# A change to a kernel

A Trainium2 kernel in Tile for eight cores. Each change is traced through the code before it is run; then its result is given, and at the end why.

## The inputs

From the reference program:

~~~python
kernel_name = 'mk_adj_preln_d2_adj_64_eb52b3'
_drawn_inputs = setup_float32
def setup_float32(seed: int = 0):
    np.random.seed(seed)
    _w = jnp.asarray
    def _rec_inputs():
        import jax
        import jax.numpy as jnp
        _gk = jax.random.key(0)
        x = -0.006082 + 1.001 * jax.random.normal(jax.random.fold_in(_gk, 1), (128, 128, 64), jnp.float32)
        _a = jax.random.bernoulli(jax.random.fold_in(_gk, 2), 0.0625, (128, 128, 128))
        _a = jnp.logical_or(_a, jnp.swapaxes(_a, -1, -2))
        _a = jnp.logical_or(_a, jnp.eye(128, dtype=bool))
        _af = _a.astype(jnp.float32)
        _af = _af * jax.random.uniform(jax.random.fold_in(_gk, 3), (128, 128, 128), jnp.float32, 0.05, 4.42607)
        adj = _af
        return x, adj
    x, adj = _rec_inputs()
    def _L0_gnn_setup():
        import jax, jax.numpy as jnp
        import numpy as np
        key = jax.random.key(0)
        ks = jax.random.split(key, 6)
        B, N, F, H, O = (2, 512, 64, 192, 64)
        x = jax.random.normal(ks[0], (B, N, F), dtype=jnp.float32)
        adj = jax.random.normal(ks[1], (B, N, N), dtype=jnp.float32)
        W1 = jax.random.normal(ks[2], (2 * F, H), dtype=jnp.float32) * (1.0 / np.sqrt(2 * F))
        b1 = jax.random.normal(ks[3], (H,), dtype=jnp.float32) * 0.02
        W2 = jax.random.normal(ks[4], (H, O), dtype=jnp.float32) * (1.0 / np.sqrt(H))
        b2 = jax.random.normal(ks[5], (O,), dtype=jnp.float32) * 0.02
        return {'x': x, 'adj': adj, 'W1': W1, 'b1': b1, 'W2': W2, 'b2': b2}
    _L0_gnn_all = _L0_gnn_setup()
    _L0_gnn_in = {k: v for k, v in _L0_gnn_all.items() if k in ('W1', 'b1', 'W2', 'b2', )}
    del _L0_gnn_all
    def _L1_gnn_setup():
        import jax, jax.numpy as jnp
        import numpy as np
        B, N, F_IN, F_OUT = (32, 2048, 64, 64)
        key = jax.random.key(0)
        k1, k2, k3 = jax.random.split(key, 3)
        vertices = jax.random.normal(k1, (B, N, F_IN), dtype=jnp.float32)
        g_mat = jax.random.uniform(k2, (B, N, N), dtype=jnp.float32)
        W = jax.random.normal(k3, (F_OUT, F_IN), dtype=jnp.float32) * (1.0 / np.sqrt(F_IN))
        return {'vertices': vertices, 'g_mat': g_mat, 'W': W}
    _L1_gnn_all = _L1_gnn_setup()
    _L1_gnn_in = {k: v for k, v in _L1_gnn_all.items() if k in ('W', )}
    del _L1_gnn_all
    return {
        "x": x,
        "adj": adj,
        "L0_gnn_W1": _L0_gnn_in["W1"],
        "L0_gnn_b1": _L0_gnn_in["b1"],
        "L0_gnn_W2": _L0_gnn_in["W2"],
        "L0_gnn_b2": _L0_gnn_in["b2"],
        "L1_gnn_W": _L1_gnn_in["W"],
    }
def setup_float32(seed=0):
    import zlib
    import numpy as np
    out = dict(_drawn_inputs(seed))
    spreads = {}
    factors = {}
    for name, (base, spread) in spreads.items():
        noise = np.random.default_rng([zlib.crc32(name.encode()), seed]).standard_normal(out[name].shape)
        drawn = base * np.exp(spread * noise) if base else spread * noise
        out[name] = jnp.asarray(drawn.astype(out[name].dtype))
    for name, factor in factors.items():
        out[name] = (out[name] * factor).astype(out[name].dtype)
    return out
def setup_inputs():
    return {k: jnp.asarray(v).astype(jnp.bfloat16) for k, v in setup_float32(0).items()}
~~~

## The kernel

This version passes the check below. Lines that stand in the diff are not repeated here, as marked.

~~~python
from contextlib import ExitStack
import concourse.bass as bass
from concourse import mybir
from concourse.masks import make_identity, make_upper_triangular
BF = mybir.dt.bfloat16
# ... lines 6 to 16 stand in the diff
def kernel(tc, ins, outs):
# ... lines 18 to 221 stand in the diff
~~~

## The check

Each version is built for the chip and then run in the instruction-level simulator with its race detector on. The run must end, and the outputs must be finite and agree with the reference within bounds. A version can fail by a data race, a semaphore race, a deadlock, NaN or inf, wrong values, a read of memory that it has not written, or a refusal by the build. The simulator fills memory that was never written with NaN and refuses most reads of bytes that still belong to an earlier tile. Tile gives a tile its slot at its first write; tiles of one tag take their slots in the order in which the code first writes them, while other ready work may be reordered; a deadlock over slots is found when the kernel is built.

## Change 1, to the kernel above

~~~diff
--- before.py
+++ after.py
@@ -6,11 +6,16 @@
 F32 = mybir.dt.float32
 ALU = mybir.AluOpType
 ACTF = mybir.ActivationFunctionType
+ENG = mybir.EngineType
 NG = 16
+NP = 8
 F = 64
 H = 192
-T0 = 34
-CHUNK = 8
+T0 = 19
+EB = 128
+NON = 512.0
+GROUPS = [[0], [1, 2], [3, 4], [5, 6], [7]]
+CHUNKS = [("A", 0, 8), ("B", 0, 8), ("X", 0, 8), ("A", 8, 8), ("B", 8, 8), ("X", 8, 8), ("L", 16, 3), ("X", 16, 3)]
 def input_shard_spec():
     s = ("core_a", "core_b", "hbm")
     return {"x": (s, None, None), "adj": (s, None, None)}
@@ -18,204 +23,504 @@
     nc = tc.nc
     x, adj, out = ins["x"], ins["adj"], outs[0]
     w1, b1, w2, b2, wl1 = (ins[k] for k in ("L0_gnn_W1", "L0_gnn_b1", "L0_gnn_W2", "L0_gnn_b2", "L1_gnn_W"))
+    mm = nc.tensor.matmul
+    kw = dict(skip_group_check=True)
+    act = nc.scalar.activation
+    dve, pool = nc.vector, nc.gpsimd
     with ExitStack() as es:
         cst = es.enter_context(tc.sbuf_pool(name="cst", bufs=1))
         wk = es.enter_context(tc.sbuf_pool(name="wk", bufs=2))
+        wk3 = es.enter_context(tc.sbuf_pool(name="wk3", bufs=3))
         ev = es.enter_context(tc.sbuf_pool(name="ev", bufs=3))
         pg = es.enter_context(tc.psum_pool(name="pg", bufs=2))
         pa = es.enter_context(tc.psum_pool(name="pa", bufs=2))
         pm = es.enter_context(tc.psum_pool(name="pm", bufs=2))
-        X = [cst.tile([128, 4, F], BF, name=f"X{q}") for q in range(4)]
-        A = [cst.tile([128, 4, 128], BF, name=f"A{q}") for q in range(4)]
-        for q in range(4):
-            (nc.scalar if q < 2 else nc.sync).dma_start(out=A[q][:], in_=adj[4 * q : 4 * q + 4].rearrange("g j k -> j g k"))
-            nc.sync.dma_start(out=X[q][:], in_=x[4 * q : 4 * q + 4].rearrange("g j f -> j g f"))
-        ident = cst.tile([128, 128], BF, name="ident")
-        make_identity(nc, ident[:])
-        tri = cst.tile([128, 128], BF, name="tri")
-        make_upper_triangular(nc, tri[:])
-        RC = cst.tile([128, 512], BF, name="RC")
-        nc.vector.memset(RC[:], 0.0)
-        W1a = cst.tile([128, H], BF, name="W1a")
-        W1b = cst.tile([128, H], BF, name="W1b")
+        A = cst.tile([128, NG, 128], BF, name="A")
+        X = cst.tile([128, NG, F], BF, name="X")
+        W1 = cst.tile([128, 2, H], BF, name="W1")
         W2t = cst.tile([128, F], BF, name="W2t")
-        W2s = cst.tile([64, F], BF, name="W2s")
         W2bd = cst.tile([128, 128], BF, name="W2bd")
         Wn = cst.tile([128, 128], BF, name="Wn")
         b2r = cst.tile([128, 2, F], BF, name="b2r")
         b1c = cst.tile([128, 2], BF, name="b1c")
-        nc.vector.memset(W2bd[:], 0.0)
-        nc.vector.memset(Wn[:], 0.0)
-        for p in (0, 64):
-            nc.gpsimd.dma_start(out=W1a[p : p + 64, :], in_=w1[0:64, :])
-            nc.gpsimd.dma_start(out=W1b[p : p + 64, :], in_=w1[64:128, :])
-            nc.gpsimd.dma_start(out=RC[p : p + 64, 3 * p : 3 * p + H], in_=w1[64:128, :])
-            nc.gpsimd.dma_start(out=W2bd[p : p + 64, p : p + 64], in_=w2[128:192, :])
-            nc.gpsimd.dma_start(out=Wn[p : p + 64, p : p + 64], in_=wl1[:, :])
-            nc.gpsimd.dma_start(out=b1c[p : p + 64, 1:2], in_=b1[128:192].unsqueeze(1))
-            nc.gpsimd.dma_start(out=b2r[:, p // 64, :], in_=b2[:].unsqueeze(0).broadcast_to([128, F]))
-        nc.gpsimd.dma_start(out=W2t[:], in_=w2[0:128, :])
-        nc.gpsimd.dma_start(out=W2s[:], in_=w2[128:192, :])
-        nc.gpsimd.dma_start(out=b1c[:, 0:1], in_=b1[0:128].unsqueeze(1))
+        RC = cst.tile([128, 384], BF, name="RC")
+        RA = cst.tile([128, 384], BF, name="RA")
+        VC = cst.tile([128, 128], BF, name="VC")
+        ident = cst.tile([128, 128], BF, name="ident")
+        tri = cst.tile([128, 128], BF, name="tri")
+        stri = cst.tile([128, 128], BF, name="stri")
+        trb = cst.tile([128, 128], BF, name="trb")
+        iot = cst.tile([128, EB], F32, name="iot")
+        iob = cst.tile([128, EB], F32, name="iob")
         b1f = cst.tile([128, 2], F32, name="b1f")
-        nc.vector.tensor_copy(b1f[:], b1c[:])
         epsc = cst.tile([128, 1], F32, name="epsc")
-        nc.vector.memset(epsc[:], 1e-5)
+        c512 = cst.tile([128, 1], F32, name="c512")
         o128 = cst.tile([128, 128], BF, name="o128")
-        nc.vector.memset(o128[:], 1.0 / 128.0)
         one = cst.tile([128, 1], BF, name="one")
-        nc.vector.memset(one[:], 1.0)
-        LA = cst.tile([128, 384], BF, name="LA")
-        nc.vector.memset(LA[:], 0.0)
-        for p in (0, 64):
-            nc.vector.tensor_tensor(LA[p : p + 64, 2 * p : 2 * p + 128], W1a[p : p + 64, 0:128], W1b[p : p + 64, 0:128], op=ALU.add)
-            nc.vector.tensor_tensor(LA[p : p + 64, 256 + p : 320 + p], W1a[p : p + 64, 128:192], W1b[p : p + 64, 128:192], op=ALU.add)
-        pw = pm.tile([128, 256], BF, name="pw", tag="mp")
-        nc.tensor.transpose(pw[:, 0:128], W1b[:, 0:128], ident[:])
-        nc.tensor.transpose(pw[0:64, 128:256], W1b[:, 128:192], ident[:])
+        S1 = cst.tile([128, H], BF, name="S1")
         W1bT = cst.tile([128, 256], BF, name="W1bT")
-        nc.vector.tensor_copy(W1bT[:, 0:128], pw[:, 0:128])
-        nc.vector.tensor_copy(W1bT[0:64, 128:256], pw[0:64, 128:256])
-        pv = pm.tile([128, F], F32, name="pv", tag="mp")
-        nc.tensor.matmul(pv[:], lhsT=W1bT[:, 0:128], rhs=W2t[:], start=True, stop=False)
-        nc.tensor.matmul(pv[:], lhsT=W1bT[0:64, 128:256], rhs=W2s[:], start=False, stop=True)
-        for p in (0, 64):
-            nc.vector.tensor_scalar(RC[p : p + 64, 384 + p : 448 + p], pv[p : p + 64, :], -1.0, None, op0=ALU.mult)
-        pwt = pm.tile([128, 128], BF, name="pwt", tag="mp")
-        nc.tensor.transpose(pwt[:], Wn[:], ident[:])
         WTbd = cst.tile([128, 128], BF, name="WTbd")
-        nc.vector.tensor_copy(WTbd[:], pwt[:])
-        adjT = [cst.tile([128, 512], BF, name=f"adjT{q}") for q in range(4)]
-        mkT = [cst.tile([128, 512], BF, name=f"mkT{q}") for q in range(4)]
-        rk = [cst.tile([128, 512], BF, name=f"rk{q}") for q in range(4)]
-        ne = [cst.tile([128, 4], F32, name=f"ne{q}") for q in range(4)]
-        hn = [cst.tile([128, 4, F], BF, name=f"hn{q}") for q in range(4)]
-        G = {}
+        XR = cst.tile([128, NG, F], F32, name="XR")
+        adjT = cst.tile([128, NG * 128], BF, name="adjT")
+        RK = cst.tile([128, NG * 128], BF, name="RK")
+        mks = cst.tile([128, NG * 128], BF, name="mks")
+        ne = cst.tile([128, NG], F32, name="ne")
+        offs = cst.tile([128, 2, NG], F32, name="offs")
+        E8 = [cst.tile([128, 8, 2, F], BF, name=f"E8_{p}") for p in range(NP)]
+        def adj_load(eng, a, b):
+            eng.dma_start(out=A[:, a:b, :], in_=adj[a:b].rearrange("g j k -> j g k"))
+        def x_load(eng, a, b):
+            eng.dma_start(out=X[:, a:b, :], in_=x[a:b].rearrange("g j f -> j g f"))
+        def gcols(g, n=1):
+            return slice(g * 128, (g + n) * 128)
         def layernorm_stats(xin, n, tag):
             st = wk.tile([128, n, 6], F32, name=f"st{tag}")
             mv = wk.tile([128, n, 2], F32, name=f"mv{tag}")
             for g in range(n):
-                nc.vector.bn_stats(out=st[:, g, :], in_=xin[:, g, :])
-                nc.vector.bn_aggr(out=mv[:, g, :], in_=st[:, g, :])
-            sd = wk.tile([128, n], F32, name=f"sd{tag}")
-            nc.scalar.activation(sd[:], mv[:, :, 1], ACTF.Sqrt, bias=epsc[:])
+                dve.bn_stats(out=st[:, g, :], in_=xin[:, g, :])
+                dve.bn_aggr(out=mv[:, g, :], in_=st[:, g, :])
             rs = wk.tile([128, n], F32, name=f"rs{tag}")
-            nc.vector.reciprocal(rs[:], sd[:])
+            act(rs[:], mv[:, :, 1], ACTF.Sqrt, bias=epsc[:])
+            dve.reciprocal(rs[:], rs[:])
             return mv, rs
-        def quad_prep(q):
-            pt = pm.tile([128, 512], BF, name="pt", tag="mp")
-            for g in range(4):
-                nc.tensor.transpose(pt[:, g * 128 : (g + 1) * 128], A[q][:, g, :], ident[:])
-            nc.scalar.activation(adjT[q][:], pt[:], ACTF.Copy)
-            nc.vector.tensor_scalar(mkT[q][:], adjT[q][:], 0.0, None, op0=ALU.is_gt)
-            pr = pm.tile([128, 512], F32, name="pr", tag="mp")
-            nc.tensor.matmul(pr[:], lhsT=tri[:], rhs=mkT[q][:], start=True, stop=True)
-            nc.vector.tensor_tensor(rk[q][:], pr[:], mkT[q][:], op=ALU.mult)
-            pd = pm.tile([128, 4], F32, name="pd", tag="mp")
-            for g in range(4):
-                nc.tensor.matmul(pd[:, g : g + 1], lhsT=mkT[q][:, g * 128 : (g + 1) * 128], rhs=one[:], start=(g == 0), stop=True, skip_group_check=True)
-            nc.vector.tensor_scalar(ne[q][:], pd[:], float(T0), float(-T0), op0=ALU.min, op1=ALU.add)
-            mv, rs = layernorm_stats(X[q], 4, "a")
-            xm = wk.tile([128, 4, F], F32, name="xm")
-            nc.gpsimd.tensor_tensor(xm[:], X[q][:], mv[:, :, 0:1].broadcast_to([128, 4, F]), op=ALU.subtract)
-            nc.gpsimd.tensor_tensor(hn[q][:], xm[:], rs[:].unsqueeze(2).broadcast_to([128, 4, F]), op=ALU.mult)
-        def quad_slots(q):
-            G[q] = wk.tile([128, T0, 512], BF, name="G")
-            for t in range(T0):
-                nc.vector.tensor_scalar(G[q][:, t, :], rk[q][:], float(t + 1), None, op0=ALU.is_equal)
-        def pair_prep(p):
-            q, o = p // 2, (p % 2) * 2
+        def ranks(grp):
+            g0, n = 2 * grp[0], 2 * len(grp)
+            c = gcols(g0, n)
+            yield "P"
+            pt = pm.tile([128, n * 128], BF, name="pt", tag="mp")
+            for g in range(n):
+                nc.tensor.transpose(pt[:, gcols(g)], A[:, g0 + g, :], ident[:])
+            yield "E"
+            act(adjT[:, c], pt[:], ACTF.Copy)
+            mk = wk.tile([128, n * 128], BF, name="mk")
+            dve.tensor_scalar(mk[:], adjT[:, c], 0.0, None, op0=ALU.is_gt)
+            yield "P"
+            pr = pm.tile([128, n * 128], F32, name="pr", tag="mp")
+            mm(pr[:], lhsT=trb[:], rhs=mk[:], start=True, stop=True)
+            yield "E"
+            act(RK[:, c], pr[:], ACTF.Identity, bias=c512[:])
+            dve.tensor_scalar(mks[:, c], RK[:, c], float(T0), None, op0=ALU.is_lt)
+            yield "P"
+            pd = pm.tile([128, 4 * n], F32, name="pd", tag="mp")
+            for g in range(n):
+                mm(pd[:, g : g + 1], lhsT=mk[:, gcols(g)], rhs=one[:], start=(g == 0), stop=True, **kw)
+            yield "E"
+            dve.tensor_scalar(ne[:, g0 : g0 + n], pd[:, 0:n], float(T0), float(-T0), op0=ALU.min, op1=ALU.add)
+            ov = wk.tile([128, n], BF, name="ov")
+            dve.tensor_scalar(ov[:], pd[:, 0:n], float(-T0), 0.0, op0=ALU.add, op1=ALU.max)
+            yield "P"
+            mm(pd[:, 2 * n : 3 * n], lhsT=stri[:], rhs=ov[:], start=False, stop=True, **kw)
+            mm(pd[:, 3 * n : 4 * n], lhsT=tri[:], rhs=ov[:], start=False, stop=True, **kw)
+            yield "E"
+            act(offs[:, :, g0 : g0 + n], pd[:, 2 * n : 4 * n].rearrange("p (a n) -> p a n", a=2), ACTF.Copy)
+        def overflow_edges(grp, lohi, res, pfx=""):
+            g0, n = 2 * grp[0], 2 * len(grp)
+            pl = cst if pfx else wk
+            yield "P"
+            pk = pm.tile([128, n * 128], BF, name="pk", tag="mp")
+            for g in range(n):
+                nc.tensor.transpose(pk[:, gcols(g)], RK[:, gcols(g0 + g)], ident[:])
+            yield "E"
+            rko = pl.tile([128, n, 128], BF, name=pfx + "rko")
+            jl = pl.tile([128, n, EB], BF, name=pfx + "jl")
+            J = pl.tile([128, n, EB], BF, name=pfx + "J")
+            for g in range(n):
+                lo, hi = lohi[:, 0, g0 + g : g0 + g + 1], lohi[:, 1, g0 + g : g0 + g + 1]
+                act(rko[:, g, :], pk[:, gcols(g)], ACTF.Identity, bias=lo)
+                pool.tensor_scalar(jl[:, g, :], iot[:], lo, None, op0=ALU.is_ge)
+                pool.tensor_scalar(J[:, g, :], iot[:], hi, None, op0=ALU.is_ge)
+            pool.tensor_tensor(J[:], J[:], jl[:], op=ALU.subtract)
+            yield "E"
+            yield "E"
+            yield "P"
+            pj = pm.tile([128, n * 128], BF, name="pj", tag="mp")
+            for g in range(n):
+                nc.tensor.transpose(pj[:, gcols(g)], J[:, g, :], ident[:])
+            yield "E"
+            JT = pl.tile([128, n, 128], BF, name=pfx + "JT")
+            act(JT[:].rearrange("p g j -> p (g j)"), pj[:], ACTF.Copy, scale=-1.0)
+            yield "P"
+            pq = pm.tile([128, n, EB], F32, name="pq", tag="mp")
+            for g in range(n):
+                mm(pq[:, g, :], lhsT=rko[:, g, :], rhs=J[:, g, :], start=True, stop=True, **kw)
+            yield "E"
+            K = pl.tile([128, n, EB], BF, name=pfx + "K")
+            dve.tensor_tensor(K[:], pq[:], iob[:].unsqueeze(1).broadcast_to([128, n, EB]), op=ALU.is_equal)
+            for i, p in enumerate(grp):
+                res[p] = (J, JT, K, 2 * i)
+        def nodes(p, res, pfx=""):
+            pl = cst if pfx else wk
+            yield "E"
+            xin = X[:, 2 * p : 2 * p + 2, :]
+            mv, rs = layernorm_stats(xin, 2, pfx + "a")
+            hn = wk.tile([128, 2, F], BF, name=pfx + "hn")
+            for g in range(2):
+                dve.tensor_scalar(hn[:, g, :], xin[:, g, :], mv[:, g, 0:1], rs[:, g : g + 1], op0=ALU.subtract, op1=ALU.mult)
+            if not pfx:
+                pool.tensor_copy(XR[:, 2 * p : 2 * p + 2, :], xin)
+            yield "P"
             ph = pm.tile([128, 128], BF, name="ph", tag="mp")
-            nc.tensor.transpose(ph[:], hn[q][:, o : o + 2, :].rearrange("p g f -> p (g f)"), ident[:])
-            hT = wk.tile([128, 128], BF, name="hT")
-            nc.vector.tensor_scalar(hT[:], ph[:], 0.0, None, op0=ALU.max)
-            pc = pm.tile([128, 512], F32, name="pc", tag="mp")
-            nc.tensor.matmul(pc[:], lhsT=hT[:], rhs=RC[:], start=True, stop=False, skip_group_check=True)
-            nc.tensor.matmul(pc[:, 384:512], lhsT=o128[:], rhs=b2r[:].rearrange("p a f -> p (a f)"), start=False, stop=True, skip_group_check=True)
-            C = wk.tile([128, 512], BF, name="C")
-            nc.scalar.activation(C[:], pc[:], ACTF.Copy)
+            nc.tensor.transpose(ph[:], hn[:].rearrange("p g f -> p (g f)"), ident[:])
+            yield "E"
+            hT = pl.tile([128, 128], BF, name=pfx + "hT")
+            dve.tensor_scalar(hT[:], ph[:], 0.0, None, op0=ALU.max)
+            yield "P"
+            pc = pm.tile([128, 384], F32, name="pc", tag="mp")
+            mm(pc[:], lhsT=hT[:], rhs=RC[:], start=True, stop=True)
+            yield "E"
+            C = pl.tile([128, 384], BF, name=pfx + "C")
+            act(C[:], pc[:], ACTF.Copy)
+            yield "P"
             pat = pm.tile([128, 384], F32, name="pat", tag="mp")
-            for i in range(3):
-                nc.tensor.matmul(pat[:, i * 128 : (i + 1) * 128], lhsT=LA[:, i * 128 : (i + 1) * 128], rhs=hT[:], start=True, stop=True, skip_group_check=True)
-            aT = wk.tile([128, 384], BF, name="aT")
-            nc.scalar.activation(aT[:, 0:256], pat[:, 0:256], ACTF.Identity, bias=b1f[:, 0:1])
-            nc.scalar.activation(aT[:, 256:384], pat[:, 256:384], ACTF.Identity, bias=b1f[:, 1:2])
-            ra = wk.tile([128, 384], BF, name="ra")
-            nc.vector.tensor_scalar(ra[:], aT[:], 0.0, None, op0=ALU.max)
-            return C, aT, ra
-        def pair_main(p, C, aT, ra):
-            q, o = p // 2, (p % 2) * 2
-            acc = pa.tile([128, 512], F32, name="acc")
-            mm = nc.tensor.matmul
-            kw = dict(skip_group_check=True)
-            for g in range(2):
-                mm(acc[:, g * F : (g + 1) * F], lhsT=mkT[q][:, (o + g) * 128 : (o + g + 1) * 128], rhs=C[:, 384 + g * F : 448 + g * F], start=(g == 0), stop=False, **kw)
-            mm(acc[:, 128:192], lhsT=ra[:, 0:128], rhs=W2t[:], start=False, stop=False, **kw)
-            mm(acc[:, 192:256], lhsT=ra[:, 128:256], rhs=W2t[:], start=False, stop=False, **kw)
-            mm(acc[:, 128:256], lhsT=ra[:, 256:384], rhs=W2bd[:], start=False, stop=True, **kw)
-            for t0 in range(0, T0, CHUNK):
-                n = min(CHUNK, T0 - t0)
-                for kind in range(3):
-                    gp = pg.tile([128, CHUNK, 128], F32, name="gp")
-                    for u in range(0, n, 4):
-                        m = min(4, n - u)
-                        def gsl(g):
-                            return G[q][:, t0 + u : t0 + u + m, (o + g) * 128 : (o + g + 1) * 128]
-                        if kind < 2:
-                            mm(gp[:, u : u + m, :], lhsT=C[:, kind * H : kind * H + 128], rhs=gsl(kind), start=True, stop=True, **kw)
+            mm(pat[:, 0:128], lhsT=RA[:, 0:128], rhs=hT[:], start=True, stop=True, **kw)
+            mm(pat[:, 128:256], lhsT=RA[:, H : H + 128], rhs=hT[:], start=True, stop=True, **kw)
+            for g in range(2):
+                mm(pat[64 * g : 64 * g + 64, 256:384], lhsT=RA[:, H * g + 128 : H * g + H], rhs=hT[:], start=True, stop=True, **kw)
+            yield "E"
+            aT = pl.tile([128, 384], BF, name=pfx + "aT")
+            act(aT[:, 0:256], pat[:, 0:256], ACTF.Identity, bias=b1f[:, 0:1])
+            act(aT[:, 256:384], pat[:, 256:384], ACTF.Identity, bias=b1f[:, 1:2])
+            ra = pl.tile([128, 384], BF, name=pfx + "ra")
+            pool.tensor_scalar(ra[:], aT[:], 0.0, None, op0=ALU.max)
+            yield "P"
+            pan = pm.tile([128, 512], F32, name="pan", tag="mp")
+            mm(pan[:, 0:384], lhsT=hT[:], rhs=RA[:], start=True, stop=False, **kw)
+            mm(pan[:, 384:512], lhsT=hT[:], rhs=VC[:], start=False, stop=False, **kw)
+            mm(pan[:, 384:512], lhsT=o128[:], rhs=b2r[:].rearrange("p a f -> p (a f)"), start=False, stop=True, **kw)
+            yield "E"
+            AD = pl.tile([128, 512], BF, name=pfx + "AD")
+            act(AD[:], pan[:], ACTF.Copy)
+            res[p] = (C, aT, ra, AD)
+        def overflow_add(p, ovf, nd, acc, pfx=""):
+            (J, JT, K, o), (C, aT, ra, AD) = ovf[p], nd[p]
+            pl = cst if pfx else wk
+            yield "P"
+            pe = pm.tile([128, 384], F32, name="pe", tag="mp")
+            for g in range(2):
+                c0 = g * H
+                mm(pe[:, g * 128 : (g + 1) * 128], lhsT=C[:, c0 : c0 + 128], rhs=K[:, o + g, :], start=(g == 0), stop=False, **kw)
+                mm(pe[:, g * 128 : (g + 1) * 128], lhsT=AD[:, c0 : c0 + 128], rhs=J[:, o + g, :], start=False, stop=True, **kw)
+            for M, oh in ((C, K), (AD, J)):
+                for g in range(2):
+                    c0 = g * H + 128
+                    mm(pe[g * 64 : g * 64 + 64, 256:384], lhsT=M[:, c0 : c0 + 64], rhs=oh[:, o + g, :], start=False, stop=(M is AD), **kw)
+            yield "E"
+            RO = pl.tile([128, 384], BF, name=pfx + "RO")
+            act(RO[:, 0:256], pe[:, 0:256], ACTF.Relu, bias=b1f[:, 0:1], scale=-1.0)
+            act(RO[:, 256:384], pe[:, 256:384], ACTF.Relu, bias=b1f[:, 1:2], scale=-1.0)
+            yield "P"
+            py = pm.tile([128, 128], F32, name="py", tag="mp")
+            mm(py[:, 0:64], lhsT=RO[:, 0:128], rhs=W2t[:], start=True, stop=False, **kw)
+            mm(py[:, 64:128], lhsT=RO[:, 128:256], rhs=W2t[:], start=False, stop=False, **kw)
+            mm(py[:, 0:128], lhsT=RO[:, 256:384], rhs=W2bd[:], start=False, stop=True, **kw)
+            yield "E"
+            Y = pl.tile([128, 128], BF, name=pfx + "Y")
+            dve.tensor_tensor(Y[:], py[:], b2r[:].rearrange("p a f -> p (a f)"), op=ALU.add)
+            yield "P"
+            if pfx:
+                fa = pm.tile([128, 128], F32, name="fa", tag="mp")
+                for g in range(2):
+                    mm(fa[:, g * F : (g + 1) * F], lhsT=JT[:, o + g, :], rhs=Y[:, g * F : (g + 1) * F], start=(g == 0), stop=True, **kw)
+                yield "E"
+                xr = XR[:, 2 * p : 2 * p + 2, :]
+                dve.tensor_tensor(xr, fa[:].rearrange("p (g f) -> p g f", g=2), xr, op=ALU.add)
+                return
+            a = acc[p]
+            for g in range(2):
+                mm(a[:, g * F : (g + 1) * F], lhsT=JT[:, o + g, :], rhs=Y[:, g * F : (g + 1) * F], start=False, stop=False, **kw)
+                mm(a[:, g * F : (g + 1) * F], lhsT=mks[:, gcols(2 * p + g)], rhs=AD[:, 384 + g * F : 448 + g * F], start=False, stop=False, **kw)
+            mm(a[:, 128:192], lhsT=ra[:, 0:128], rhs=W2t[:], start=False, stop=False, **kw)
+            mm(a[:, 192:256], lhsT=ra[:, 128:256], rhs=W2t[:], start=False, stop=False, **kw)
+            mm(a[:, 128:256], lhsT=ra[:, 256:384], rhs=W2bd[:], start=False, stop=True, **kw)
+        def run(gen):
+            for _ in gen:
+                pass
+        mx = []
+        def fallback_count():
+            allo = cst.tile([128, 1], F32, name="allo")
+            dve.tensor_reduce(allo[:], offs[:, 1, :], axis=mybir.AxisListType.X, op=ALU.max)
+            mxi = cst.tile([128, 1], mybir.dt.int32, name="mxi")
+            dve.tensor_copy(mxi[:], allo[:])
+            mx.append(mxi)
+        def fallback():
+            m = nc.values_load(mx[0][127:128, 0:1], min_val=0, max_val=128 * 128)
+            with tc.If(m > EB):
+                lohi = cst.tile([128, 2, NG], F32, name="lohi")
+                dve.tensor_copy(lohi[:], offs[:])
+                with tc.For_i(EB, m, EB):
+                    dve.tensor_scalar(lohi[:], lohi[:], float(-EB), None, op0=ALU.add)
+                    for p in range(NP):
+                        fo, fn = {}, {}
+                        run(overflow_edges([p], lohi, fo, "f"))
+                        run(nodes(p, fn, "f"))
+                        run(overflow_add(p, fo, fn, None, "f"))
+        def base(p, acc):
+            a = acc[p]
+            for g in range(2):
+                xr = XR[:, 2 * p + g, :]
+                dve.scalar_tensor_tensor(xr, a[:, 128 + g * F : 192 + g * F], ne[:, 2 * p + g : 2 * p + g + 1], xr, op0=ALU.mult, op1=ALU.add)
+            xr = XR[:, 2 * p : 2 * p + 2, :]
+            dve.tensor_tensor(xr, a[:, 0:128].rearrange("p (g f) -> p g f", g=2), xr, op=ALU.add)
+        def tail(p, cc):
+            xr = XR[:, 2 * p : 2 * p + 2, :]
+            yield "E"
+            mv, rs = layernorm_stats(xr, 2, "b")
+            nmr = wk.tile([128, 2], F32, name="nmr")
+            dve.scalar_tensor_tensor(nmr[:], mv[:, :, 0], -1.0, rs[:], op0=ALU.mult, op1=ALU.mult)
+            h2 = wk.tile([128, 2, F], BF, name="h2")
+            for g in range(2):
+                act(h2[:, g, :], xr[:, g, :], ACTF.Relu, bias=nmr[:, g : g + 1], scale=rs[:, g : g + 1])
+            yield "P"
+            pg2 = pm.tile([128, 256], F32, name="pg2", tag="mp")
+            for g in range(2):
+                mm(pg2[g * 64 : g * 64 + 64, 0:128], lhsT=h2[:, g, :], rhs=adjT[:, gcols(2 * p + g)], start=True, stop=True, **kw)
+            yield "E"
+            agT = wk.tile([128, 128], BF, name="agT")
+            act(agT[:], pg2[:, 0:128], ACTF.Copy)
+            yield "P"
+            mm(pg2[:, 128:256], lhsT=agT[:], rhs=WTbd[:], start=True, stop=True, **kw)
+            yield "E"
+            y = wk.tile([128, 2, F], BF, name="y")
+            dve.tensor_tensor(y[:], pg2[:, 128:256].rearrange("p (g f) -> p g f", g=2), xr, op=ALU.add)
+            cc.remote_dma_broadcast_einops(E8[p][:], y[:], remote_sem=cc.sems[p], repeat="R p g f -> S p R g f")
+        G = {}
+        gdone = {}
+        of_pair = {p: gi for gi, grp in enumerate(GROUPS) for p in grp}
+        def slot(gi, t):
+            grp = GROUPS[gi]
+            n = 256 * len(grp)
+            if gi not in G:
+                G[gi] = wk.tile([128, T0, n], BF, name="G")
+            c = 256 * grp[0]
+            dve.tensor_scalar(G[gi][:, t, :], RK[:, c : c + n], float(t), None, op0=ALU.is_equal)
+            gdone[gi] = t + 1
+        def slots_upto(gi, t):
+            for u in range(gdone.get(gi, 0), t):
+                slot(gi, u)
+        acc, nd, ovf = {}, {}, {}
+        def gather(p, ch):
+            kind, t0, n = ch
+            gi = of_pair[p]
+            slots_upto(gi, t0 + n)
+            j0 = 256 * GROUPS[gi].index(p)
+            C = nd[p][0]
+            gp = pg.tile([128, 8, 128], F32, name="gp")
+            def gsl(g, u, m):
+                return G[gi][:, t0 + u : t0 + u + m, j0 + g * 128 : j0 + (g + 1) * 128]
+            if kind == "L":
+                for g in range(2):
+                    mm(gp[:, 4 * g : 4 * g + n, :], lhsT=C[:, g * H : g * H + 128], rhs=gsl(g, 0, n), start=True, stop=True, **kw)
+                return gp
+            for u in range(0, n, 4):
+                m = min(4, n - u)
+                if kind == "X":
+                    for g in range(2):
+                        mm(gp[g * 64 : g * 64 + 64, u : u + m, :], lhsT=C[:, g * H + 128 : g * H + H], rhs=gsl(g, u, m), start=True, stop=True, **kw)
+                else:
+                    g = "AB".index(kind)
+                    mm(gp[:, u : u + m, :], lhsT=C[:, g * H : g * H + 128], rhs=gsl(g, u, m), start=True, stop=True, **kw)
+            return gp
+        def v4(t, n):
+            return t[:].rearrange("p (a u) j -> p a u j", a=2)[:, :, 0:n, :]
+        def evac(p, ch, gp):
+            kind, t0, n = ch
+            Et = ev.tile([128, 8, 128], BF, name="E")
+            if kind == "L":
+                act(v4(Et, n), v4(gp, n), ACTF.Copy)
+            else:
+                act(Et[:, 0:n, :], gp[:, 0:n, :], ACTF.Copy)
+            return Et
+        def slotmax(p, ch, Et):
+            kind, t0, n = ch
+            aT = nd[p][1]
+            R = ev.tile([128, 8, 128], BF, name="R")
+            if kind == "L":
+                a = aT[:, 0:256].rearrange("p (a j) -> p a j", a=2)
+                for g in range(2):
+                    dve.tensor_tensor(R[:, 4 * g : 4 * g + n, :], Et[:, 4 * g : 4 * g + n, :], a[:, g, :].unsqueeze(1).broadcast_to([128, n, 128]), op=ALU.max)
+            else:
+                i = "ABX".index(kind)
+                dve.tensor_tensor(R[:, 0:n, :], Et[:, 0:n, :], aT[:, gcols(i)].unsqueeze(1).broadcast_to([128, n, 128]), op=ALU.max)
+            return R
+        def slotsum(p, ch, R):
+            kind, t0, n = ch
+            first = p not in acc
+            if first:
+                acc[p] = pa.tile([128, 512], F32, name="acc")
+            a = acc[p]
+            if kind == "X":
+                for u in range(n):
+                    mm(a[:, 0:128], lhsT=R[:, u, :], rhs=W2bd[:], start=False, stop=False, **kw)
+                return
+            for g in range(2):
+                if kind == "L" or kind == "AB"[g]:
+                    for u in range(n):
+                        mm(a[:, g * F : (g + 1) * F], lhsT=R[:, u + (4 * g if kind == "L" else 0), :], rhs=W2t[:], start=first and u == 0, stop=False, **kw)
+        order = {ENG.PE, ENG.Activation, ENG.DVE}
+        with tc.collective(replica_groups=[list(range(8))], shared_outs=[e[:] for e in E8], sems=8) as cc, tc.manual_schedule(engines=order):
+            adj_load(nc.sync, 0, 2)
+            x_load(nc.sync, 0, 2)
+            for d in range(2):
+                nc.scalar.dma_start(out=W1[64 * d : 64 * d + 64, :, :], in_=w1[:, :].rearrange("(a f) h -> f a h", a=2))
+            make_identity(nc, ident[:])
+            make_upper_triangular(nc, tri[:])
+            pool.memset(RC[:], 0.0)
+            pool.memset(RA[:], 0.0)
+            nc.sync.dma_start(out=b1c[:, 0:1], in_=b1[0:128].unsqueeze(1))
+            for d in (0, 64):
+                nc.sync.dma_start(out=b1c[d : d + 64, 1:2], in_=b1[128:192].unsqueeze(1))
+            nc.scalar.dma_start(out=W2t[:], in_=w2[0:128, :])
+            adj_load(nc.sync, 2, 6)
+            x_load(nc.sync, 2, 16)
+            adj_load(nc.sync, 6, 10)
+            adj_load(nc.sync, 10, 16)
+            dve.memset(W2bd[:], 0.0)
+            dve.memset(Wn[:], 0.0)
+            dve.memset(epsc[:], 1e-5)
+            dve.memset(c512[:], NON)
+            dve.memset(o128[:], 1.0 / 128.0)
+            dve.memset(one[:], 1.0)
+            for d in (0, 64):
+                pool.dma_start(out=W2bd[d : d + 64, d : d + 64], in_=w2[128:192, :])
+            pool.dma_start(out=b2r[:], in_=b2[:].unsqueeze(0).unsqueeze(0).broadcast_to([128, 2, F]))
+            for d in (0, 64):
+                pool.dma_start(out=Wn[d : d + 64, d : d + 64], in_=wl1[:, :])
+            pool.iota(iot[:], pattern=[[1, EB]], base=0, channel_multiplier=0, allow_small_or_imprecise_dtypes=True)
+            pool.iota(iob[:], pattern=[[-1, EB]], base=-T0, channel_multiplier=0, allow_small_or_imprecise_dtypes=True)
+            dve.tensor_tensor(stri[:], tri[:], ident[:], op=ALU.subtract)
+            dve.scalar_tensor_tensor(trb[:], ident[:], -NON, stri[:], op0=ALU.mult, op1=ALU.add)
+            rg = ranks(GROUPS[0])
+            ng = nodes(0, nd)
+            def upto(gen, k):
+                for _ in range(k):
+                    next(gen, None)
+            upto(rg, 3)
+            dve.tensor_tensor(S1[:], W1[:, 0, :], W1[:, 1, :], op=ALU.add)
+            act(RC[0:64, 0:H], W1[0:64, 1, :], ACTF.Copy)
+            act(RC[64:128, H : 2 * H], W1[64:128, 1, :], ACTF.Copy)
+            upto(rg, 1)
+            upto(ng, 2)
+            upto(rg, 1)
+            for d in range(2):
+                dve.tensor_scalar(RA[64 * d : 64 * d + 64, H * d : H * d + H], S1[64 * d : 64 * d + 64, :], 1.0, None, op0=ALU.mult)
+            dve.tensor_copy(b1f[:], b1c[:])
+            upto(ng, 3)
+            slots_upto(0, 4)
+            upto(ng, 2)
+            upto(ng, 1)
+            slots_upto(0, 8)
+            def weights():
+                yield "P"
+                pw = pm.tile([128, 384], BF, name="pw", tag="mp")
+                nc.tensor.transpose(pw[:, 0:128], W1[:, 1, 0:128], ident[:])
+                nc.tensor.transpose(pw[0:64, 128:256], W1[:, 1, 128:H], ident[:])
+                nc.tensor.transpose(pw[:, 256:384], Wn[:], ident[:])
+                yield "E"
+                act(W1bT[:, 0:128], pw[:, 0:128], ACTF.Copy)
+                act(W1bT[0:64, 128:256], pw[0:64, 128:256], ACTF.Copy)
+                act(WTbd[:], pw[:, 256:384], ACTF.Copy)
+                dve.memset(VC[:], 0.0)
+                yield "P"
+                pv = pm.tile([128, F], F32, name="pv", tag="mp")
+                mm(pv[:], lhsT=W1bT[:, 0:128], rhs=W2t[:], start=True, stop=False)
+                mm(pv[:], lhsT=W1bT[0:64, 128:256], rhs=W2bd[0:64, 0:64], start=False, stop=True)
+                yield "E"
+                for d in (0, 64):
+                    act(VC[d : d + 64, d : d + 64], pv[d : d + 64, :], ACTF.Copy, scale=-1.0)
+            side = []
+            done = set()
+            def add(key, gen):
+                st = [key, gen, next(gen, None)]
+                side.append(st)
+            def advance(st):
+                st[2] = next(st[1], None)
+                if st[2] is None:
+                    side.remove(st)
+                    done.add(st[0])
+            def force(*keys):
+                for st in list(side):
+                    if st[0] in keys:
+                        while st[2] is not None:
+                            advance(st)
+            def phase(ph, limit):
+                k = 0
+                for st in list(side):
+                    if k == limit:
+                        break
+                    if st[2] == ph:
+                        advance(st)
+                        k += 1
+            add("w", weights())
+            side.append(["n0", ng, "P"])
+            side.append(["r0", rg, "P"])
+            add("e0", overflow_edges(GROUPS[0], offs, ovf))
+            flow = [(p, ch) for p in range(NP) for ch in CHUNKS]
+            N = len(flow)
+            nchk = len(CHUNKS)
+            gp, Et, R = {}, {}, {}
+            FBP = 2
+            for i in range(N + 2):
+                p, c = divmod(i, nchk)
+                if i < N:
+                    if c == 0:
+                        force(f"n{p}")
+                        if p:
+                            force(f"r{of_pair[p]}")
+                        if p == FBP:
+                            force(*[f"r{k}" for k in range(len(GROUPS))])
+                            fallback()
+                            for q in range(p - 1):
+                                add(f"t{q}", tail(q, cc))
+                        if p == 0:
+                            add("r1", ranks(GROUPS[1]))
+                            add("n1", nodes(1, nd))
+                            add("r2", ranks(GROUPS[2]))
+                            add("r3", ranks(GROUPS[3]))
+                            add("r4", ranks(GROUPS[4]))
                         else:
-                            mm(gp[0:64, u : u + m, :], lhsT=C[:, 128:192], rhs=gsl(0), start=True, stop=True, **kw)
-                            mm(gp[64:128, u : u + m, :], lhsT=C[:, 320:384], rhs=gsl(1), start=True, stop=True, **kw)
-                    ab = aT[:, kind * 128 : (kind + 1) * 128].unsqueeze(1).broadcast_to([128, n, 128])
-                    R = ev.tile([128, CHUNK, 128], BF, name="R")
-                    E = ev.tile([128, CHUNK, 128], BF, name="E")
-                    nc.scalar.activation(E[:, 0:n, :], gp[:, 0:n, :], ACTF.Copy)
-                    nc.vector.tensor_tensor(R[:, 0:n, :], E[:, 0:n, :], ab, op=ALU.max)
-                    last = t0 + n >= T0
-                    for u in range(n):
-                        if kind < 2:
-                            mm(acc[:, kind * F : (kind + 1) * F], lhsT=R[:, u, :], rhs=W2t[:], start=False, stop=False, **kw)
+                            if p + 1 < NP:
+                                add(f"n{p + 1}", nodes(p + 1, nd))
+                            gi = of_pair[p]
+                            if gi + 1 < len(GROUPS) and GROUPS[gi][-1] == p:
+                                add(f"e{gi + 1}", overflow_edges(GROUPS[gi + 1], offs, ovf))
+                    if c == 3:
+                        if p == 0:
+                            force("w", "n0", "r0", "e0")
                         else:
-                            mm(acc[:, 0:128], lhsT=R[:, u, :], rhs=W2bd[:], start=False, stop=(last and u == n - 1), **kw)
-            return acc
-        def pair_tail(p, acc, E8, cc):
-            q, o = p // 2, (p % 2) * 2
-            t1 = wk.tile([128, 2, F], F32, name="t1")
-            for g in range(2):
-                nc.vector.scalar_tensor_tensor(t1[:, g, :], acc[:, 128 + g * F : 192 + g * F], ne[q][:, o + g : o + g + 1], X[q][:, o + g, :], op0=ALU.mult, op1=ALU.add)
-            x2 = wk.tile([128, 2, F], F32, name="x2")
-            nc.vector.tensor_tensor(x2[:], acc[:, 0:128].rearrange("p (g f) -> p g f", g=2), t1[:], op=ALU.add)
-            mv, rs = layernorm_stats(x2, 2, "b")
-            xm2 = wk.tile([128, 2, F], F32, name="xm2")
-            nc.vector.tensor_tensor(xm2[:], x2[:], mv[:, :, 0:1].broadcast_to([128, 2, F]), op=ALU.subtract)
-            h2 = wk.tile([128, 2, F], BF, name="h2")
-            nc.vector.scalar_tensor_tensor(h2[:], xm2[:], 0.0, rs[:].unsqueeze(2).broadcast_to([128, 2, F]), op0=ALU.max, op1=ALU.mult)
-            pg2 = pm.tile([128, 128], F32, name="pg2", tag="mp")
-            for g in range(2):
-                nc.tensor.matmul(pg2[g * 64 : g * 64 + 64, :], lhsT=h2[:, g, :], rhs=adjT[q][:, (o + g) * 128 : (o + g + 1) * 128], start=True, stop=True, skip_group_check=True)
-            agT = wk.tile([128, 128], BF, name="agT")
-            nc.scalar.activation(agT[:], pg2[:], ACTF.Copy)
-            po = pm.tile([128, 128], F32, name="po", tag="mp")
-            nc.tensor.matmul(po[:], lhsT=agT[:], rhs=WTbd[:], start=True, stop=True)
-            y = wk.tile([128, 2, F], BF, name="y")
-            nc.vector.tensor_tensor(y[:], po[:].rearrange("p (g f) -> p g f", g=2), x2[:], op=ALU.add)
-            cc.remote_dma_broadcast_einops(E8[:], y[:], remote_sem=cc.sems[p], repeat="R p g f -> S p R g f")
-        E8 = [cst.tile([128, 8, 2, F], BF, name=f"E8_{p}") for p in range(8)]
-        ov = out.rearrange("(r g) j f -> j r g f", r=8)
-        with tc.collective(replica_groups=[list(range(8))], shared_outs=[e[:] for e in E8], sems=8) as cc:
-            quad_prep(0)
-            quad_slots(0)
-            pp = pair_prep(0)
-            for p in range(8):
-                if p % 2 == 0 and p < 6:
-                    quad_prep(p // 2 + 1)
-                nxt = pair_prep(p + 1) if p < 7 else None
-                if p % 2 == 0 and p < 6:
-                    quad_slots(p // 2 + 1)
-                acc = pair_main(p, *pp)
-                pair_tail(p, acc, E8[p], cc)
-                pp = nxt
-            for p in range(8):
+                            force(f"e{of_pair[p]}")
+                        add(f"o{p}", overflow_add(p, ovf, nd, acc))
+                    if p == 0 and c == 6:
+                        add("e1", overflow_edges(GROUPS[1], offs, ovf))
+                    if p == FBP - 1 and c == nchk - 2:
+                        force(*[f"r{k}" for k in range(len(GROUPS))])
+                        fallback_count()
+                    gp[i] = gather(*flow[i])
+                phase("P", 2)
+                if i >= 2:
+                    slotsum(*flow[i - 2], R.pop(i - 2))
+                if i < N:
+                    Et[i] = evac(*flow[i], gp.pop(i))
+                if 1 <= i <= N:
+                    R[i - 1] = slotmax(*flow[i - 1], Et.pop(i - 1))
+                phase("E", 3)
+                if i >= 2 and (i - 2) % nchk == nchk - 1:
+                    q = (i - 2) // nchk
+                    force(f"o{q}")
+                    base(q, acc)
+                    if q >= FBP - 1:
+                        add(f"t{q}", tail(q, cc))
+                if i < N:
+                    gi = of_pair[p]
+                    grp = GROUPS[gi]
+                    if gdone[gi] < T0:
+                        slots_upto(gi, min(T0, gdone[gi] + 2))
+                    elif gi + 1 < len(GROUPS) and f"r{gi + 1}" in done and p == grp[-1]:
+                        slots_upto(gi + 1, min(T0, gdone.get(gi + 1, 0) + 2))
+            while side:
+                phase("P", 2)
+                phase("E", 3)
+            ov = out.rearrange("(r g) j f -> j r g f", r=8)
+            for p in range(NP):
                 cc.wait_inc(cc.sems[p], 16, acquire=[E8[p][:]])
                 for g in range(2):
                     nc.sync.dma_start(out=ov[:, :, 2 * p + g, :], in_=E8[p][:, :, g, :])
~~~

### Trace

1. Hunks in order.
 - Constants: T0 goes from 34 to 19. `NP`, `EB`, `NON`, `GROUPS` and `CHUNKS` are new.
 - Pools: an unused `wk3` is added. pg, pa and pm keep two buffers each.
 - Setup tiles: `A`, `X` and `W1` become single tiles. `RC`, `RA`, `VC`, `trb`, `stri`, `RK`, `mks`, `offs` and `XR` are new in `cst`.
 - Helpers become generators that yield "P" or "E": `ranks`, `overflow_edges`, `nodes`, `overflow_add`, `tail`, `weights`.
 - `fallback` adds an If and a For_i for more than 128 overflow edges.
 - The main loop becomes a software pipeline under `tc.manual_schedule`, with a `side` list, `force` and `phase`.
 - Outputs still use `E8` and `cc.sems[p]`.

2. PSUM space. `gp` is [128, 8, 128] fp32, 4096 bytes, so two banks, and two buffers take four. `acc` takes two banks and tag `mp` takes two. The total is eight banks, which is what the memory has.

3. SBUF space. `G` is at most 19*512*2 = 19456 bytes per buffer, where the old one was 34*512*2 = 34816. The `E8` tiles are 2048 bytes each, eight of them. The total shrinks at its largest term, so no exact sum is needed.

4. Does `acc` keep its sums under one start flag? The first chunk is ("A", 0, 8). It issues `start=first and u == 0` on columns 0:64, which clears the bank's written bits. Chunk B writes columns 64:128 with start False onto clear bits and overwrites. Columns 128:256 are first written by `ra[:, 0:128]` and `ra[:, 128:256]`, and the `W2bd` product then adds. The Trainium skill's PSUM page states this: a matmul without the flag overwrites where the bit is clear. The sums hold.

5. Does `acc` run out of slots? `base(p)` is emitted at i = 8p+9, and `acc[p+2]` is first written at i = 8p+18. Two buffers suffice.

6. Startup, ranks of group 0. The first five yields of `ranks` are 1 P, 2 E (after pt), 3 P (after adjT, mk), 4 E (after pr), 5 P (after RK, mks). The calls `upto(rg, 3)`, `upto(rg, 1)`, `upto(rg, 1)` make five nexts, so RK for columns 0:256 is emitted. `trb` is built from `stri` before the first of them. The label `["r0", rg, "P"]` matches the fifth yield.

7. Startup, nodes of pair 0. The yields are 1 E, 2 P (after hn), 3 E (after ph), 4 P (after hT), 5 E (after pc), 6 P (after C), 7 E (after pat), 8 P (after aT, ra), 9 E (after pan). The calls are 2, 3, 2 and 1, so eight nexts. The generator stands at yield 8, and `["n0", ng, "P"]` is right. The pan matmuls, `AD` and `res[p] = (C, aT, ra, AD)` are still to come.

8. Operands used up to that point. `RC` is memset on pool and filled by two `act` copies before the pc step, which is next number five. `RA` is memset and both halves are written in the `for d in range(2)` loop before `upto(ng, 3)`, and pat runs only in the later `upto(ng, 2)`. `b1f` is copied before aT. These reads follow their writes.

9. Who writes `VC`? Searching the printed code gives its `cst.tile` declaration, `dve.memset(VC[:], 0.0)` and `act(VC[d : d + 64, d : d + 64], pv[...], ..., scale=-1.0)`. Both writes are inside `weights()`, after its first and third yields. No setup memset names `VC`; the pool memsets name `RC` and `RA`, and the vector ones name `W2bd`, `Wn`, `epsc`, `c512`, `o128` and `one`.

10. How far is `weights()` when `VC` is first read? `add("w", weights())` makes one `next`, which stops at the first `yield "P"`. Nothing in it, not even the transposes into `pw`, is emitted. `n0` and `r0` are then appended, and `add("e0", ...)` also makes only one next.

11. First loop trip: i = 0 gives `p, c = 0, 0`. Since `c == 0`, `force(f"n{p}")` runs with the key "n0". Its loop advances only entries whose `st[0] in keys`, so "w" stays at its first yield. `n0` advances from yield 8 and emits `mm(pan[:, 384:512], lhsT=hT[:], rhs=VC[:], start=False, stop=False, **kw)`, then `AD` from `pan`.

12. Could something emit "w" earlier? The only calls that advance it are `phase("P", 2)`, which comes after `gather` in the same trip, and `force("w", "n0", "r0", "e0")` at c == 3. The latter looks like the intended place for `n0` to finish after `w`, but `n0` is already gone by then. Nor could the force at c == 0 be skipped: `gather` reads `nd[p][0]`, and `nd[0]` is set only when the generator ends.

13. Could dependency tracking close it? Tile derives dependencies from the accesses as traced, so the matmul has no earlier writer of `VC` to wait for, and the later memset becomes a write after that read. Besides, `manual_schedule(engines=order)` names PE, Activation and DVE as the engines kept in code order. The pan matmul therefore takes `VC` with no writer in front. `VC` has a `cst` slot of its own and no earlier occupant that could lend it finite data.

14. Consequence. In the simulator these bytes were never written, so the matmul reads unwritten memory. Left unchecked, NaN would enter `pan[:, 384:512]`, then `AD[:, 384:512]`, then `acc` through the `mks` product, and so pair 0's output. The unwritten read comes before any NaN reaches an output. Pairs 1 to 7 are better off: "w" is forced at i = 3, and `force("n1")` comes at i = 8.

15. Remaining places, briefly. `C` of pair p+2 is written from about i = 8p+10, after `force(o{p})` at 8p+9, so its two buffers hold. `J` of group 2 is begun at i = 16, after pair 0's last use at i = 9. The two `mp` slots shared by tiles that live across two P steps (`pd`, `pg2`) are a possible slot deadlock under some interleavings; this was not traced to the end, and the printed lines do not show it arising at i = 0.

16. Weighing. The read of `VC` before any write is certain on every schedule, sits in the first loop trip and concerns a tile with no other writer. The `mp` slot question is only possible. The forecast is a failure by a read of memory that was never written. A lesser chance is that the build itself reports it, since `VC` has no slot before its first write.

Verdict before the run: it reads memory that it has not written, or goes out of bounds (chance of passing: 4 in 100).

### Result

The version read memory that it had not written, or went out of bounds.

~~~text
concourse.bass_interp.WorkerFailure: Worker process crashed during simulation: 1 (exit code 1), 2 (exit code 1), 4 (exit code 1), 6 (exit code 1), 7 (exit code 1), 8 (exit code 1)
Worker 1 raised RuntimeError: Attempt to read data for sbuf tensor VC_125 (id: 16) accessed memory that's uninitialized
(The other workers' errors are in this exception's `raised`, and on stderr.)
~~~

## Trying a fix

Steps 10 to 12 found this fault: `VC_125` in the message is the tile `VC`, read by the pan matmul that `force(f"n{p}")` emits while "w" stands at its first yield. The repair must finish "w" before "n0", without releasing "e0" ahead of "r0".

~~~diff
--- before.py
+++ after.py
@@ -464,7 +464,6 @@
                 if i < N:
                     if c == 0:
-                        force(f"n{p}")
-                        if p:
-                            force(f"r{of_pair[p]}")
+                        force("w", f"n{p}")
+                        force(f"r{of_pair[p]}")
                         if p == FBP:
                             force(*[f"r{k}" for k in range(len(GROUPS))])
~~~

`side` lists "w" before "n0", so one force writes `VC` before the pan matmul. Finishing "w" early alone would let "e0" read `offs` in trip 0 before "r0" writes it; the unconditional force of "r0" prevents that. Until i = 16 the recounted `pd` tiles leave an `mp` slot usable. A numerical fault elsewhere, hidden by the stopped run, or a slot conflict in the changed interleaving remains possible. Chance of passing: 82 in 100.

The patched version passed the check.

The run confirms that the patched order clears the `VC` read and passes the check; it was not run on a chip. It does not show that forcing "r0" was needed, as no run had "w" forced alone. The patch cures the fault but gives up spreading "w" and "r0" over trips around the first gathers. Finishing `weights()` during startup, and adding "e0" after "r0" ends, is another place, untested.

## Why change 1 failed

The deciding rule is the checker's: never-written bytes may as a rule not be read as an operand of a matmul. The writes of `VC` are in the code, but its order puts them after the read. Before the change the same values lay in `RC[:, 384:512]`, filled in straight-line setup before `pair_prep(0)`.

A chip could give wrong values: by the code, the matmul would multiply whatever bytes lay there, and `AD` carries them into pair 0's `acc` (not run).

The trace in hindsight. The forecast was right. Step 11 decided it, resting on step 10 and on the writers listed in step 9.

Step 1, "`RC`, `RA`, `VC` ... are new in `cst`": `RC` already stood there as [128, 512] and shrinks to [128, 384].

Step 9, "after its first and third yields": the memset follows the second yield and the copies the fourth.

Step 12, "The only calls that advance it are `phase("P", 2)` ... and `force(...)`": `phase("E", 3)` advances it too, also later than the force at i = 0.

The failing run reached simulation, so the build found no deadlock over the `mp` slots doubted in step 15; the patched version, with its own interleaving, passed too.

To carry over. When work is split into generators that a driver advances, list each tile's writes and reads by yield. Check that, in the order in which the driver advances the generators, by `force` or by `phase`, the first read of each tile comes after the write it needs, from the first trip on.
